# A change to a kernel

A Trainium2 kernel in raw Bass. Each change is traced through the code before it is run; then its result is given, and at the end why.

## The inputs

The reference program's inputs, by name, type and shape:

~~~text
x: float32 [64, 64, 256]
itok_B_0_15: int32 [64]
itok_B_6_14: int32 [64]
L0_cond_down_W: float32 [64, 256]
L0_cond_down_b: float32 [64]
L0_cond_up_W: float32 [256, 64]
L0_cond_up_b: float32 [256]
L0_cond_expert_W: float32 [16, 64, 64]
L0_cond_expert_b: float32 [16, 64]
L0_cond_domain_emb: float32 [16, 64]
L0_cond_ln_gamma: float32 [256]
L0_cond_ln_beta: float32 [256]
L1_cond_ln_g: float32 [256]
L1_cond_ln_b: float32 [256]
L1_cond_subj_emb: float32 [32, 64]
L1_cond_hyp_w1: float32 [64, 128]
L1_cond_hyp_b1: float32 [128]
L1_cond_hyp_w2: float32 [128, 128]
L1_cond_hyp_b2: float32 [128]
L1_cond_sty_w1: float32 [128, 64]
L1_cond_sty_b1: float32 [64]
L1_cond_sty_w2: float32 [64, 512]
L1_cond_sty_b2: float32 [512]
L1_cond_router_w: float32 [256, 8]
L1_cond_exp_w1: float32 [8, 256, 1024]
L1_cond_exp_b1: float32 [8, 1024]
L1_cond_exp_w2: float32 [8, 1024, 256]
L1_cond_exp_b2: float32 [8, 256]
~~~

## The kernel

This version passes the check below. Parts that the changes do not touch are left out, as marked.

~~~python
from contextlib import ExitStack
import concourse.bass as bass
from concourse import mybir
F32 = mybir.dt.float32
F16 = mybir.dt.float16
I32 = mybir.dt.int32
U32 = mybir.dt.uint32
ALU = mybir.AluOpType
ACT = mybir.ActivationFunctionType
AX = mybir.AxisListType.X
P = 128
ITEMS, T, D = 64, 64, 256
A, ADAPTERS = 64, 16
SUBJECTS, SE, SH = 32, 64, 128
EXPERTS, FF = 8, 1024
TOKENS = ITEMS * T
DC = D // P
FC = FF // P
GROUP = 512
GROUPS = TOKENS // GROUP
GT = GROUP // P
GI = GROUP // T
SUB = 2
SLOTS = SUB * P
TILES = (2 * TOKENS + EXPERTS * (SLOTS - 1)) // SLOTS
QUEUE = TOKENS + SLOTS
IDLE = EXPERTS * QUEUE
NONE_ROW = ADAPTERS
CHUNK = 1024
CHUNKS = 2 * EXPERTS * DC * FF // CHUNK
CUTS = CHUNKS // GROUPS
W2_AT = EXPERTS * DC * FF
LOOP_FROM = 2
STAGES = 4
WSCALE = 256.0
ROW_TOKEN, ROW_DIFF, ROW_FIRST, ROW = 2 * D, 2 * D + 2, 2 * D + 4, 2 * D + 8
LN_G, LN_B, HYP_B1, HYP_B2, STY_B2, B1 = 0, DC, 2 * DC, 2 * DC + 1, 2 * DC + 2, 4 * DC + 2
FEATURE_COLS = B1 + EXPERTS * FC
class At:
    def __init__(self, h, c=0):
        self.g = h * 2 + c
        self.par = c % 2
        self.half = h + c // 2
def wait(eng, sem, value):
    if not isinstance(value, int) or value > 0:
        eng.wait_ge(sem, value)
def wait_apart(eng, held, *waits):
    waits = [(sem, value if isinstance(value, int) else eng.to_reg(value)) for sem, value in waits]
    if not isinstance(waits[0][1], int):
        eng.wait_ge(held, 1)
    for sem, value in waits:
        wait(eng, sem, value)
def upto(g, n, most):
    return min(g + n, most) if isinstance(g, int) else g + n
def bcast(ap, axis, shape):
    return ap.unsqueeze(axis).broadcast_to(shape)
def spread(ap, partitions):
    return ap.partition_broadcast(partitions).rearrange("q o n -> q (o n)")
def build(nc, x, ids, subject_ids, down_w, down_b, up_w, up_b, adapter_w, adapter_b, domain_emb,
# ... lines 60 to 64 left out
    queues = nc.dram_tensor("queues", (IDLE + SLOTS, ROW // 2), U32, kind="Internal").ap()
    with ExitStack() as whole:
        def sem(name):
            return whole.enter_context(nc.semaphore(name))
        def keep(name, shape, dt):
            return whole.enter_context(nc.sbuf_tensor(name, shape, dt))
        w_high = keep("w_high", [P, CHUNKS * CHUNK], F16)
        w_low = keep("w_low", [P, CHUNKS * CHUNK], F16)
        feat = keep("feat", [P, FEATURE_COLS], F32)
        ident16 = keep("ident16", [P, P], F16)
        tile_expert = keep("tile_expert", [1, TILES], I32)
        tile_row = keep("tile_row", [1, TILES], I32)
        tile_expert_f = keep("tile_expert_f", [P, TILES], F32)
        banks = whole.enter_context(nc.psum_tensor("banks", [P, 8, 512], F32))
        dense(nc, sem, locals())
        experts(nc, sem, locals())
def dense(nc, sem, env):
# ... lines 82 to 87 left out
    w_high, w_low, feat, ident16, tile_expert, tile_row, tile_expert_f, banks = (
        env[n] for n in ("w_high", "w_low", "feat", "ident16", "tile_expert", "tile_row",
                         "tile_expert_f", "banks"))
    with ExitStack() as ctx:
        def sb(name, shape, dt=F32):
            return ctx.enter_context(nc.sbuf_tensor(name, shape, dt))
# ... lines 94 to 101 left out
        ab = sb("ab", [A, 2])
# ... lines 103 to 107 left out
        item_beta = sb("item_beta", [P, DC, ITEMS])
        item_add = sb("item_add", [P, A])
        h_rows = sb("h_rows", [P, 2, GT, ROW], F16)
# ... lines 111 to 153 left out
        def scr(rows, cols):
            at[0] += cols
            return scratch[0:rows, at[0] - cols:at[0]]
# ... lines 157 to 170 left out
        hy1 = scr(SH, ITEMS)
        hy2 = scr(SH, ITEMS)
        st1 = scr(SH // 2, ITEMS)
        style = scr(P, DC * ITEMS)
# ... lines 175 to 183 left out
        G = TILES * EXPERTS
        assert 3 * G + 2 * TILES + 8 * 16 + TOKENS // SLOTS * EXPERTS <= 2 * GT * D
        tabs = rb[:, :, :, :].rearrange("p a t d -> p (a t d)")
        def grid(k):
            return tabs[:, k * G:(k + 1) * G].rearrange("p (i e) -> p i e", e=EXPERTS)
        def line(k):
            return tabs[:, 3 * G + k * TILES:3 * G + (k + 1) * TILES]
        def per_expert(k):
            at = 3 * G + 2 * TILES + k * EXPERTS
            return tabs[:, at:at + EXPERTS]
        over = tabs[:, 3 * G + 2 * TILES + 8 * 16:3 * G + 2 * TILES + 8 * 16 + TOKENS // SLOTS * EXPERTS]
        def float_field(rows, at):
            return rows[:, :, at:at + 2].bitcast(F32).rearrange("p t o -> p (t o)")
        def token_field(rows, flat):
            field = rows[:, :, ROW_TOKEN:ROW_TOKEN + 2] if len(rows.shape) == 3 else rows[:, :, :, ROW_TOKEN:ROW_TOKEN + 2]
            return field.bitcast(I32).rearrange(flat)
# ... lines 200 to 207 left out
        early_loaded, late_loaded = sem("early_loaded"), sem("late_loaded")
        pool_consts, cleared_zero = sem("pool_consts"), sem("cleared_zero")
        rows_cleared, rows_numbered, filled = sem("rows_cleared"), sem("rows_numbered"), sem("filled")
        ids_float, hot_ready, select_done, select_copied = (
            sem("ids_float"), sem("hot_ready"), sem("select_done"), sem("select_copied"))
        net_done, net_ready, style_step, lnz_ready = (
            sem("net_done"), sem("net_ready"), sem("style_step"), sem("lnz_ready"))
# ... lines 215 to 235 left out
        scattered = [sem("scattered0"), sem("scattered1")]
        counted, counts_known, table_step = sem("counted"), sem("counts_known"), sem("table_step")
        N_EARLY, N_LATE = 8, 8
        N_POOL = 13
        SELECTS = A // 16
        def iterations(eng, body, first=LOOP_FROM, until=GROUPS // 2, after={}):
            for i in range(2 * first):
                body(At(i // 2, i % 2))
                if i in after:
                    after[i]()
            with eng.Fori(first, until) as h:
                body(At(h, 0))
                body(At(h, 1))
            for i in range(2 * until, GROUPS + 2):
                body(At(i // 2, i % 2))
        def back(i, n):
            if isinstance(i.g, int):
                g = i.g - n
                return At(g // 2, g % 2) if 0 <= g < GROUPS else None
            return At(i.half, i.par - n)
        def chunks(i):
            if isinstance(i.g, int) and i.g >= GROUPS:
                return []
            return [(i.g * CUTS + s, s) for s in range(CUTS)]
        def fill_queues(eng, first):
            with eng.Fori(first * EXPERTS // 2, (first + 1) * EXPERTS // 2) as e:
                count = eng.value_load(counts[0:1, bass.ds(e, 1)], min_val=0, max_val=TOKENS)
                eng.dma_start(queues[bass.ds(e * QUEUE + count, SLOTS)].rearrange("(s p) d -> p s d", p=P),
                              bcast(pad_row[:].bitcast(U32), 1, [P, SUB, ROW // 2])).then_inc(filled, 16)
        with nc.Block() as block:
            @block.sync
            def _(sp):
                def of(rows, g):
                    return rows[g] if isinstance(g, int) else rows[bass.ds(g, 1)].rearrange("o p t d -> (o p) t d")
                def load_x(i):
                    sp.dma_start(xb[:, i.par], of(x_rows, i.g)).then_inc(x_loaded[i.par], 16)
                def load_adapters(i):
                    wait(sp, adapt_done, i.g - 1)
                    sp.dma_start(wnow[:, i.par], wsel[:, bass.ds(i.g * GI * A, GI * A)]).then_inc(wnow_loaded[i.par], 16)
                def load_weights(i):
                    for q, slot in chunks(i):
                        wait(sp, w_low_ready, q - STAGES + 1)
                        src = expert_w[q] if isinstance(q, int) else expert_w[bass.ds(q, 1)].rearrange("o p c -> (o p) c")
                        sp.dma_start(stage[:, slot], src).then_inc(stage_loaded[slot], 16)
# ... lines 280 to 288 left out
                for dst, src in ((hw1, hyp_w1), (feat[:], feature), (hw2, hyp_w2), (sw1, sty_w1), (sw2, sty_w2),
                                 (g0[:], spread(gamma0, P)), (b0[:], spread(beta0, P)), (rw[:], router_w)):
                    sp.dma_start(dst, src).then_inc(late_loaded, 16)
                sp.wait_ge(select_copied, SELECTS)
                load_adapters(At(0, 0))
                sp.wait_ge(cleared_zero, 1)
                sp.dma_start(spare_rows, zero_out).then_inc(spare_stored, 16)
                sp.wait_ge(rows_numbered, 2)
                sp.dma_start(queues[IDLE:IDLE + SLOTS].rearrange("(s p) d -> p s d", p=P),
                             bcast(pad_row[:].bitcast(U32), 1, [P, SUB, ROW // 2])).then_inc(filled, 16)
                def body(i):
                    first = isinstance(i.g, int) and i.g == 0
                    if (s1 := back(i, 0)) is not None and not first:
                        load_adapters(s1)
                    if not first:
                        load_weights(i)
                    if (s2 := back(i, 1)) is not None:
                        if not isinstance(i.g, int) or i.g + 1 < GROUPS:
                            wait_apart(sp, ids_loaded, (up_done, s2.g + 1))
                            load_x(At(s2.half + 1, s2.par))
                        sp.wait_ge(x1_ready, s2.g + 1)
                        sp.dma_start(of(out_rows, s2.g), rb[:, s2.par]).then_inc(x1_stored[s2.par], 16)
# ... lines 311 to 318 left out
            def _(pool):
                def iota(dst, pattern, base=0, channel=0):
                    return nc.gpsimd.iota(dst, pattern, base=base, channel_multiplier=channel,
                                          allow_small_or_imprecise_dtypes=True)
# ... lines 323 to 348 left out
                def rstd(g, mv, mv_sem, rs, used_sem, ve_sem, rs_sem):
                    wait_apart(pool, select_copied, (mv_sem, g + 1), (used_sem, g))
                    nc.gpsimd.tensor_scalar(rs[:], mv[:, :, 1], 1e-5, None, ALU.add).then_inc(ve_sem, 1)
                    pool.wait_ge(ve_sem, g + 1)
                    nc.gpsimd.tensor_tensor(rs[:], rs[:], minus_half[:, 0:GT], ALU.pow).then_inc(rs_sem, 1)
                SENDS = [(t, k) for t in range(GT) for k in range(2)]
                def scatter(i, sends):
                    wait_apart(pool, select_copied, (slots_known, i.g + 1))
                    for t, k in sends:
                        nc.gpsimd.indirect_dma_start(
                            out=queues, out_offset=bass.IndirectOffsetOnAxis(ap=slot[:, i.par, t, k:k + 1], axis=0),
                            in_=h_rows[:, i.par, t, :].bitcast(U32), in_offset=None).then_inc(scattered[i.par], 16)
                def body(i):
                    s2, s3, s4 = back(i, 1), back(i, 2), back(i, 3)
                    if s2 is not None:
# ... lines 364 to 371 left out
                    if s4 is not None:
                        scatter(s4, SENDS[3:])
                pool.wait_ge(select_copied, SELECTS)
                iterations(pool, body)
                scatter(At(GROUPS // 2, -1), SENDS)
                for par in range(2):
                    pool.wait_ge(scattered[par], GROUPS // 2 * GT * 2 * 16)
            @block.tensor
            def _(pe):
                def item_rows():
                    pe.wait_ge(early_loaded, 16 * N_EARLY)
                    pe.wait_ge(hot_ready, 3)
                    nc.tensor.matmul(banks[0:ITEMS, 7, 0:A], hot_w[0:ADAPTERS], t_ab, start=True, stop=False)
                    nc.tensor.matmul(banks[0:ITEMS, 7, 0:A], hot_e, t_de, start=False, stop=True)
                    nc.tensor.matmul(banks[0:SE, 7, A:A + ITEMS], t_se, hot_s, start=True, stop=True).then_inc(net_done, 1)
                def select():
                    pe.wait_ge(table_loaded, 16)
                    for b in range(SELECTS):
                        wait(pe, select_copied, b - 1)
                        for k in range(8):
                            q = b * 8 + k
                            last = nc.tensor.matmul(banks[:, 4 + b % 2, k * ITEMS:(k + 1) * ITEMS],
                                                    table[:, q * 2 * A:(q + 1) * 2 * A], hot_w, start=True, stop=True)
                        last.then_inc(select_done, 1)
                def style_network():
                    pe.wait_ge(late_loaded, 16 * N_LATE)
                    for w, src, bank, n, k in ((hw1, se_sb, 4, SH, 1), (hw2, hy1, 5, SH, 2), (sw1, hy2, 4, SH // 2, 3)):
                        pe.wait_ge(net_ready, k + 1)
                        nc.tensor.matmul(banks[0:n, bank, 0:ITEMS], w, src, start=True, stop=True).then_inc(net_done, 1)
                    pe.wait_ge(net_ready, 5)
                    for c in range(2 * DC):
                        last = nc.tensor.matmul(banks[:, 5, c * ITEMS:(c + 1) * ITEMS], sw2[:, c * P:(c + 1) * P],
                                                st1, start=True, stop=True)
                    last.then_inc(net_done, 1)
                    pe.wait_ge(net_ready, 6)
                def into_features(i):
                    pe.wait_ge(x_loaded[i.par], (i.half + 1) * 16)
                    for c in range(DC):
                        wait(pe, hT_ready, (i.g - 2) * DC + (c + 1))
                        for t in range(GT):
                            last = nc.tensor.transpose(ps_x[:, c, t * P:(t + 1) * P],
                                                       xb[:, i.par, t, c * P:(c + 1) * P], ident[:])
                        last.then_inc(xT_done, 1)
                def adapter(i):
                    if isinstance(i.g, int) and i.g == 0:
                        item_rows()
                        pe.wait_ge(dom_row, 2)
                        pe.wait_ge(net_ready, 2)
                    wait_apart(pe, dom_row, (dom_ready, i.g))
                    wait(pe, place_ready, i.g - 2)
                    nc.tensor.matmul(ps_dom, item_add[:], bcast(ident[:, bass.ds(i.g * GI, GI)], 2, [P, GI, T]),
                                     start=True, stop=False)
                    wait(pe, logits_copied, i.g - 2)
                    for c in range(DC):
                        pe.wait_ge(xT_ready, i.g * DC + (c + 1))
                        last = nc.tensor.matmul(ps_down, dw[:, c, :], xT[:, c, :], start=(c == 0), stop=(c == DC - 1))
                    last.then_inc(down_done, 1)
                    if isinstance(i.g, int) and i.g == 0:
                        select()
                    wait_apart(pe, dom_row, (wnow_loaded[i.par], (i.half + 1) * 16), (act_ready, i.g + 1))
                    for b in range(GI):
                        last = nc.tensor.matmul(ps_dom[:, b * T:(b + 1) * T], wnow[:, i.par, b * A:(b + 1) * A],
                                                act[:, b * T:(b + 1) * T], start=False, stop=(b == GI - 1))
                    last.then_inc(adapt_done, 1)
                    pe.wait_ge(dom_ready, i.g + 1)
                    wait(pe, centred_ready, i.g * GT)
                    for t in range(GT):
                        nc.tensor.matmul(ps_u[:, t, :], dom[:, t * P:(t + 1) * P], uw[:], start=True, stop=False)
                        last = nc.tensor.matmul(ps_u[:, t, :], ident[:], xb[:, i.par, t, :], start=False, stop=True)
                    last.then_inc(up_done, 1)
                def route_and_back(i):
                    pe.wait_ge(h_ready, i.g + 1)
# ... lines 444 to 455 left out
                def normed_into_features(i):
                    pe.wait_ge(n_ready, i.g + 1)
                    pe.wait_ge(xT_ready, min(i.g + 2, GROUPS) * DC if isinstance(i.g, int) else (i.g + 2) * DC)
                    for c in range(DC):
                        for t in range(GT):
                            last = nc.tensor.transpose(ps_x[:, c, t * P:(t + 1) * P], nb[:, t, c * P:(c + 1) * P], ident[:])
                        last.then_inc(nT_done, 1)
                def rank(i):
                    pe.wait_ge(chosen_ready, i.g + 1)
                    pe.wait_ge(dom_ready, upto(i.g, 3, GROUPS))
                    wait(pe, sum_ready, i.g)
                    nc.tensor.matmul(ps_rank, earlier16[:], chosen[:], start=True, stop=False)
                    for n in range(1, GT):
                        nc.tensor.matmul(ps_rank[:, n:GT, :], ones16[:], chosen[:, 0:GT - n, :], start=False, stop=False)
                    for t in range(GT):
                        last = nc.tensor.matmul(ps_rank, ones16[:], bcast(chosen_sum[:, t, :], 1, [P, GT, EXPERTS]),
                                                start=False, stop=(t == GT - 1))
                    last.then_inc(rank_done, 1)
                pe.wait_ge(pool_consts, N_POOL)
                def body(i):
                    s1, s2, s3 = back(i, 0), back(i, 1), back(i, 2)
                    if s1 is not None:
                        into_features(s1)
                        adapter(s1)
                    if s3 is not None:
                        route_and_back(s3)
                    if s2 is not None:
                        normed_into_features(s2)
                    if s3 is not None:
                        rank(s3)
                iterations(pe, body, after={0: style_network})
                pe.wait_ge(sum_ready, GROUPS)
                for t in range(GT):
                    last = nc.tensor.matmul(banks[:, 6, 0:EXPERTS], ones16[:], chosen_sum[:, t, :],
                                            start=(t == 0), stop=(t == GT - 1))
                last.then_inc(counted, 1)
            @block.scalar
            def _(sc):
                def softplus():
                    sc.wait_ge(net_ready, 6)
                    nc.scalar.activation(absz, style, ACT.Abs).then_inc(style_step, 1)
                    sc.wait_ge(style_step, 1)
                    nc.scalar.activation(expz, absz, ACT.Exp, scale=-1.0).then_inc(style_step, 1)
                    sc.wait_ge(style_step, 2)
                    nc.scalar.activation(lnz, expz, ACT.Ln, bias=1.0).then_inc(lnz_ready, 1)
                def cut_high(i, some):
                    for q, slot in chunks(i)[some]:
                        sc.wait_ge(stage_loaded[slot], (i.g + 1) * 16)
                        nc.scalar.activation(w_high[:, bass.ds(q * CHUNK, CHUNK)], stage[:, slot], ACT.Copy,
                                             scale=WSCALE).then_inc(w_high_ready, 1)
                def features_out(i):
                    for c in range(DC):
                        sc.wait_ge(xT_done, i.g * DC + (c + 1))
                        wait(sc, down_done, i.g)
                        nc.scalar.activation(xT[:, c, :], ps_x[:, c, :], ACT.Copy).then_inc(xT_ready, 1)
                def activate(i):
                    sc.wait_ge(down_done, i.g + 1)
                    wait(sc, adapt_done, i.g)
                    if isinstance(i.g, int) and i.g == 0:
                        sc.wait_ge(early_loaded, 16 * N_EARLY)
                    nc.scalar.activation(act[:], ps_down, ACT.Gelu, bias=ab[:, 0:1]).then_inc(act_ready, 1)
                def adapted(i):
                    sc.wait_ge(adapt_done, i.g + 1)
                    wait(sc, up_done, i.g)
                    nc.scalar.activation(dom[0:A], ps_dom, ACT.Copy).then_inc(dom_ready, 1)
                def item_norm(i):
                    sc.wait_ge(aff_c_ready, (i.g + 1) * 3)
                    for b in range(GI):
                        v = hT[:, 0, b * T:(b + 1) * T]
                        last = nc.scalar.activation(v, v, ACT.Identity, scale=aff_a[:, 0, b:b + 1],
                                                    bias=aff_c[:, 0, b:b + 1])
                    last.then_inc(h_ready, 1)
                def logits(i):
                    sc.wait_ge(logits_done, i.g + 1)
                    wait(sc, top_at_ready, i.g)
                    nc.scalar.activation(lg[:], ps_lg, ACT.Copy).then_inc(logits_copied, 1)
                def high(i):
                    sc.wait_ge(back_done, i.g + 1)
                    if isinstance(i.g, int) and i.g == 0:
                        sc.wait_ge(rows_numbered, 2)
                    wait(sc, scattered[i.par], i.half * GT * 2 * 16)
                    nc.scalar.activation(h_rows[:, i.par, :, 0:D], ps_h, ACT.Copy).then_inc(high_ready, 1)
                def layer_norm(i):
                    sc.wait_ge(shift1_ready, i.g + 1)
                    wait(sc, nT_done, i.g * DC)
                    for t in range(GT):
                        last = nc.scalar.activation(nb[:, t, :], rb[:, i.par, t, :], ACT.Identity,
                                                    scale=rs1[:, t:t + 1], bias=shift1[:, t:t + 1])
                    last.then_inc(n_ready, 1)
                    if isinstance(i.g, int) and i.g == 0:
                        sc.wait_ge(spare_stored, 16)
                        sc.wait_ge(late_loaded, 16 * N_LATE)
                def scale_features(i):
                    for c in range(DC):
                        sc.wait_ge(nT_done, i.g * DC + (c + 1))
                        wait(sc, back_done, i.g)
                        nc.scalar.activation(hT[:, c, :], ps_x[:, c, :], ACT.Identity,
                                             scale=feat[:, LN_G + c:LN_G + c + 1],
                                             bias=feat[:, LN_B + c:LN_B + c + 1]).then_inc(hT_ready, 1)
                def body(i):
                    s1, s2, s3 = back(i, 0), back(i, 1), back(i, 2)
                    if s1 is not None:
                        features_out(s1)
                        cut_high(i, slice(0, 2))
                        activate(s1)
                        cut_high(i, slice(2, 3))
                        adapted(s1)
                    cut_high(i, slice(3, 4))
                    if s3 is not None:
                        item_norm(s3)
                    if s2 is not None:
                        layer_norm(s2)
                    if s3 is not None:
                        logits(s3)
                        high(s3)
                    if s2 is not None:
                        scale_features(s2)
                iterations(sc, body, after={1: softplus})
                sc.wait_ge(counts_known, 1)
                fill_queues(sc, 1)
            @block.vector
            def _(dve):
                V = nc.vector
                step = [0]
                def link(ins):
                    step[0] += 1
                    ins.then_inc(table_step, 1)
                    dve.wait_ge(table_step, step[0])
                V.memset(dom[A:A + 1, :], 1.0).then_inc(dom_row, 1)
                dve.wait_ge(ids_loaded, 32)
                dve.wait_ge(pool_consts, 1)
                link(V.tensor_copy(idf, ids_i))
                link(V.tensor_copy(sidf, sids_i))
                link(V.tensor_scalar(idc, idf, -1.0, float(NONE_ROW), ALU.max, ALU.min))
                link(V.tensor_scalar(hot_w, idc, 0.0, float(NONE_ROW + 1), ALU.is_lt, ALU.mult))
                link(V.tensor_tensor(idc, idc, hot_w, ALU.add))
                V.tensor_scalar(hot_w, idc, part_no[0:NONE_ROW + 1, 0:1], None, ALU.is_equal).then_inc(hot_ready, 1)
                link(V.tensor_scalar(idf, idf, 0.0, float(ADAPTERS - 1), ALU.max, ALU.min))
                V.tensor_scalar(hot_e, idf[0:ADAPTERS], part_no[0:ADAPTERS, 0:1], None, ALU.is_equal).then_inc(hot_ready, 1)
                link(V.tensor_scalar(sidf, sidf, 0.0, float(SUBJECTS - 1), ALU.max, ALU.min))
                V.tensor_scalar(hot_s, sidf, part_no[0:SUBJECTS, 0:1], None, ALU.is_equal).then_inc(hot_ready, 1)
                dve.wait_ge(net_done, 1)
                dve.wait_ge(pool_consts, N_POOL)
                V.tensor_copy(item_add[0:ITEMS], banks[0:ITEMS, 7, 0:A]).then_inc(dom_row, 1)
                V.tensor_copy(se_sb, banks[0:SE, 7, A:A + ITEMS]).then_inc(net_ready, 2)
                for b in range(SELECTS):
                    dve.wait_ge(select_done, b + 1)
                    for w in range(2):
                        last = V.tensor_copy(wsel_pairs[:, w, b * 8:(b + 1) * 8, :],
                                             banks[w * A:(w + 1) * A, 4 + b % 2, :].rearrange("a (q i) -> a q i", i=ITEMS))
                    last.then_inc(select_copied, 1)
                dve.wait_ge(rows_cleared, 7)
                V.tensor_copy(token_field(h_rows[:], "p a t o -> p a (t o)"), first_tokens).then_inc(rows_numbered, 1)
                V.tensor_copy(pad_row[:, ROW_TOKEN:ROW_TOKEN + 2].bitcast(I32), spare_no).then_inc(rows_numbered, 1)
                def style_network():
                    dve.wait_ge(late_loaded, 16 * N_LATE)
                    dve.wait_ge(net_done, 2)
                    V.tensor_scalar(hy1, banks[0:SH, 4, 0:ITEMS], feat[:, HYP_B1:HYP_B1 + 1], 0.0, ALU.add,
                                    ALU.max).then_inc(net_ready, 1)
                    dve.wait_ge(net_done, 3)
                    V.tensor_scalar(hy2, banks[0:SH, 5, 0:ITEMS], feat[:, HYP_B2:HYP_B2 + 1], None,
                                    ALU.add).then_inc(net_ready, 1)
                    dve.wait_ge(net_done, 4)
                    V.tensor_scalar(st1, banks[0:SH // 2, 4, 0:ITEMS], ab[:, 1:2], 0.0, ALU.add, ALU.max).then_inc(net_ready, 1)
                    dve.wait_ge(net_done, 5)
                    for c in range(DC):
                        V.tensor_scalar(style[:, c * ITEMS:(c + 1) * ITEMS], banks[:, 5, c * ITEMS:(c + 1) * ITEMS],
                                        feat[:, STY_B2 + c:STY_B2 + c + 1], None, ALU.add)
                    for c in range(DC):
                        last = V.tensor_scalar(item_beta[:, c, :], banks[:, 5, (DC + c) * ITEMS:(DC + c + 1) * ITEMS],
                                               feat[:, STY_B2 + DC + c:STY_B2 + DC + c + 1], None, ALU.add)
                    last.then_inc(net_ready, 1)
                def item_gammas():
                    dve.wait_ge(lnz_ready, 1)
                    gam = item_gamma[:].rearrange("p c i -> p (c i)")
                    link(V.scalar_tensor_tensor(gam, style, 0.0, lnz, ALU.max, ALU.add))
                    link(V.tensor_scalar(gam, gam, 1e-8, None, ALU.add))
                def moments_parts(src, stats, st_sem, used, g):
                    wait(dve, used, g)
                    for t in range(GT):
                        last = V.bn_stats(stats[:, t, :], src[:, t, :])
                    last.then_inc(st_sem, 1)
                def moments(stats, st_sem, mv, mv_sem, g):
                    wait_apart(dve, pool_consts, (st_sem, g + 1))
                    for t in range(GT):
                        last = V.bn_aggr(mv[:, t, :], stats[:, t, :])
                    last.then_inc(mv_sem, 1)
                def centre(i, t):
                    if t == 0:
                        dve.wait_ge(mv0_ready, i.g + 1)
                        wait(dve, x1_stored[i.par], i.half * 16)
                        wait(dve, n_ready, i.g - 1)
                    V.scalar_tensor_tensor(rb[:, i.par, t, :], ps_u[:, t, :], mv0[:, t, 0:1], g0[:], ALU.subtract,
                                           ALU.mult).then_inc(centred_ready, 1)
                def adapter_norm(i):
                    dve.wait_ge(rs0_ready, i.g + 1)
                    dve.wait_ge(centred_ready, (i.g + 1) * GT)
                    for t in range(GT):
                        v = rb[:, i.par, t, :]
                        last = V.scalar_tensor_tensor(v, v, rs0[:, t:t + 1], b0[:], ALU.mult, ALU.add)
                    last.then_inc(x1_ready, 1)
                def norm_shift(i):
                    dve.wait_ge(rs1_ready, i.g + 1)
                    wait(dve, n_ready, i.g)
                    V.scalar_tensor_tensor(shift1[:], mv1[:, :, 0], -1.0, rs1[:], ALU.mult, ALU.mult).then_inc(shift1_ready, 1)
                def item_parts(i, c):
                    dve.wait_ge(hT_ready, i.g * DC + (c + 1))
                    for b in range(GI):
                        last = V.bn_stats(statsT[:, c * GI + b, :], hT[:, c, b * T:(b + 1) * T])
                    last.then_inc(stT_ready, 1)
# ... lines 666 to 679 left out
                def item_scale(i, k):
# ... lines 681 to 692 left out
                    if k == 2:
                        V.tensor_tensor(aff_c[:], item_beta[:, :, items], aff_c[:], ALU.subtract).then_inc(aff_c_ready, 1)
                def item_norm_rest(i, add):
                    v = hT[:, 1, :].rearrange("p (b t) -> p b t", t=T)
                    if not add:
                        dve.wait_ge(aff_c_ready, i.g * 3 + 1)
                        V.tensor_tensor(v, v, bcast(aff_a[:, 1, :], 2, [P, GI, T]), ALU.mult).then_inc(scaled_ready, 1)
                    else:
                        dve.wait_ge(scaled_ready, i.g + 1)
                        dve.wait_ge(aff_c_ready, (i.g + 1) * 3)
                        V.tensor_tensor(v, v, bcast(aff_c[:, 1, :], 2, [P, GI, T]), ALU.add).then_inc(h_rest_ready, 1)
                def cut_low(i, some):
                    for q, slot in chunks(i)[some]:
                        dve.wait_ge(w_high_ready, q + 1)
                        w = bass.ds(q * CHUNK, CHUNK)
                        V.scalar_tensor_tensor(w_low[:, w], stage[:, slot], WSCALE, w_high[:, w], ALU.mult,
                                               ALU.subtract).then_inc(w_low_ready, 1)
                def best_two(i):
                    wait_apart(dve, pool_consts, (logits_copied, i.g + 1))
                    for t in range(GT):
                        last = V.max(top[:, t, :], lg[:, t, :])
                    last.then_inc(top_ready, 1)
                def their_experts(i):
                    wait_apart(dve, pool_consts, (top_ready, i.g + 1))
                    for t in range(GT):
                        last = V.max_index(top_at[:, t, :], top[:, t, :], lg[:, t, :])
                    last.then_inc(top_at_ready, 1)
                def choices(i):
                    dve.wait_ge(top_at_ready, i.g + 1)
                    V.tensor_copy(choice[:], top_at[:, :, 0:2]).then_inc(choice_ready, 1)
                def choice_masks(i):
                    dve.wait_ge(choice_ready, i.g + 1)
                    V.tensor_tensor(mask[:], bcast(expert_no[:].unsqueeze(1), 1, [P, GT, 2, EXPERTS]),
                                    bcast(choice[:], 3, [P, GT, 2, EXPERTS]), ALU.is_equal).then_inc(mask_ready, 1)
                def both_choices(i):
                    dve.wait_ge(mask_ready, i.g + 1)
                    V.tensor_tensor(chosen[:], mask[:, :, 0, :], mask[:, :, 1, :], ALU.add).then_inc(chosen_ready, 1)
                def low(i):
                    dve.wait_ge(high_ready, i.g + 1)
                    V.tensor_tensor(h_rows[:, i.par, :, D:2 * D], ps_h, h_rows[:, i.par, :, 0:D],
                                    ALU.subtract).then_inc(low_ready, 1)
                def row_fields(i):
                    dve.wait_ge(choice_ready, i.g + 1)
                    field = h_rows[:, i.par]
                    V.tensor_tensor(float_field(field, ROW_DIFF), top[:, :, 1], top[:, :, 0], ALU.subtract)
                    V.tensor_copy(float_field(field, ROW_FIRST), choice[:, :, 0])
                    tok = token_field(field, "p t o -> p (t o)")
                    V.tensor_scalar(tok, tok, float(2 * GROUP), None, ALU.add)
                def place_rows(i, k):
                    if k == 0:
                        dve.wait_ge(rank_done, i.g + 1)
                        V.tensor_tensor(place[:], ps_rank, bcast(queue_start[:], 1, [P, GT, EXPERTS]),
                                        ALU.add).then_inc(place_ready, 1)
                        V.tensor_tensor(chosen_sum[:], chosen_sum[:], chosen[:], ALU.add).then_inc(sum_ready, 1)
                    if k == 1:
                        dve.wait_ge(place_ready, i.g + 1)
                        V.tensor_tensor(mask[:], mask[:], bcast(place[:], 2, [P, GT, 2, EXPERTS]),
                                        ALU.mult).then_inc(picked_ready, 1)
                    if k == 2:
                        dve.wait_ge(picked_ready, i.g + 1)
                        V.tensor_reduce(slot_f[:], mask[:], AX, ALU.add).then_inc(slot_f_ready, 1)
                    if k == 3:
                        dve.wait_ge(slot_f_ready, i.g + 1)
                        V.tensor_copy(slot[:, i.par], slot_f[:]).then_inc(slots_known, 1)
                def body(i):
                    s1, s2, s3, s4 = (back(i, n) for n in range(4))
                    def step(group, work, *args):
                        if group is not None:
                            work(group, *args)
# ... lines 762 to 783 left out
                        moments_parts(rb[:, s2.par], stats1, st1_ready, rs1_ready, s2.g)
                    step(s3, item_scale, 0)
                    if s2 is not None:
                        moments(stats1, st1_ready, mv1, mv1_ready, s2.g)
                    step(s3, item_scale, 1)
                    step(s3, item_norm_rest, False)
                    step(s3, item_scale, 2)
                    if s1 is not None:
                        wait_apart(dve, pool_consts, (wnow_loaded[s1.par], (s1.half + 1) * 16))
                    cut_low(i, slice(0, 1))
                    step(s3, item_norm_rest, True)
                    step(s2, norm_shift)
                    cut_low(i, slice(1, 3))
                    step(s3, best_two)
                    cut_low(i, slice(3, 4))
                    step(s3, their_experts)
                    step(s3, choices)
                    step(s3, low)
                    step(s3, choice_masks)
                    step(s3, row_fields)
                    step(s3, both_choices)
                iterations(dve, body, after={0: style_network, 1: item_gammas})
                for k in range(4):
                    place_rows(At(GROUPS // 2, -1), k)
                GRID = [P, TILES, EXPERTS]
                count, ntiles, tile_end, tile_first, offset = (per_expert(k) for k in range(5))
                dve.wait_ge(counted, 1)
                for par in range(2):
                    dve.wait_ge(x1_stored[par], GROUPS // 2 * 16)
                dve.wait_ge(nT_done, GROUPS * DC)
                V.tensor_copy(counts[:], banks[0:1, 6, 0:EXPERTS]).then_inc(counts_known, 1)
                link(V.tensor_copy(count, banks[:, 6, 0:EXPERTS]))
                over_e = over.rearrange("p (e k) -> p e k", e=EXPERTS)
                OVER = [P, EXPERTS, TOKENS // SLOTS]
# ... lines 818 to 823 left out
                link(V.tensor_scalar(tile_expert_f[:], line(0), -1.0, None, ALU.add))
                V.tensor_copy(tile_expert[:], tile_expert_f[0:1])
                link(V.scalar_tensor_tensor(offset, tile_first, -float(SLOTS), queue_start[:], ALU.mult, ALU.add))
                link(V.tensor_tensor(grid(1), bcast(tile_expert_f[:], 2, GRID), bcast(expert_no[:], 1, GRID), ALU.is_equal))
# ... lines 828 to 833 left out
def experts(nc, sem, env):
    queues, out, exp_b2 = env["queues"], env["out"], env["exp_b2"]
    w_high, w_low, feat, ident16, tile_expert, tile_row, tile_expert_f, banks = (
        env[n] for n in ("w_high", "w_low", "feat", "ident16", "tile_expert", "tile_row",
                         "tile_expert_f", "banks"))
    with ExitStack() as ctx:
        def sb(name, shape, dt=F32):
            return ctx.enter_context(nc.sbuf_tensor(name, shape, dt))
# ... lines 842 to 863 left out
        PAIRS = FC // 2
        def ps_in(c):
            return banks[:, c // 2, (c % 2) * SLOTS:(c % 2 + 1) * SLOTS]
        def ps_rT(par):
            return banks[:, 4 + par, :].bitcast(F16)
        def ps_out(par):
            return banks[:, 6 + par, :].rearrange("p (s d) -> p s d", d=D)
        def part_of(par, s, k, c):
            return rows[:, par, s, k * D + c * P:k * D + (c + 1) * P]
        def field(par, place, dt):
            return rows[:, par, :, place:place + 2].bitcast(dt).rearrange("p s o -> p (s o)")
        def expert_of(eng, i):
            return eng.value_load(tile_expert[0:1, bass.ds(i.g, 1)], min_val=0, max_val=EXPERTS - 1)
        with nc.Block() as block:
            @block.sync
            def _(sp):
                def load(i):
                    row = sp.value_load(tile_row[0:1, bass.ds(i.g, 1)], min_val=0, max_val=IDLE)
                    wait(sp, rT_done, i.g - 1)
                    wait(sp, meta_taken, i.g - 1)
                    sp.dma_start(rows[:, i.par].bitcast(U32), queues[bass.ds(row, SLOTS)].rearrange("(s p) d -> p s d", p=P)
                                 ).then_inc(rows_loaded[i.par], 16)
                load(At(0, 0))
                load(At(0, 1))
                sp.dma_start(b2[:], spread(exp_b2, P)).then_inc(b2_loaded, 16)
                with sp.Fori(1, TILES // 2) as h:
                    load(At(h, 0))
                    load(At(h, 1))
                load(At(TILES // 2, 0))
            @block.gpsimd
            def _(pool):
                def add_rows(i):
                    for s in range(SUB):
                        wait_apart(pool, b2_loaded, (gated, i.g * SUB + s + 1), (added, (i.g * SUB + s) * 16))
                        nc.gpsimd.indirect_dma_start(
                            out=out, out_offset=bass.IndirectOffsetOnAxis(ap=token[:, i.par, s:s + 1], axis=0),
                            in_=yg[:, i.par, s, :], in_offset=None, compute_op=ALU.add).then_inc(added, 16)
                add_rows(At(0, 0))
# ... lines 902 to 907 left out
            @block.tensor
            def _(pe):
                def transpose_rows(i):
                    pe.wait_ge(rows_loaded[i.par], (i.half + 1) * 16)
                    wait(pe, rT_ready, i.g - 1)
                    for k in range(2):
                        for c in range(DC):
                            for s in range(SUB):
                                at = (k * DC + c) * SLOTS + s * P
                                last = nc.tensor.transpose(ps_rT(i.par)[:, at:at + P],
                                                           part_of(i.par, s, k, c), ident16[:])
                    last.then_inc(rT_done, 1)
                def layer_in(i):
                    e = expert_of(pe, i)
                    pe.wait_ge(rT_ready, i.g + 1)
                    for c in range(FC):
                        if c % 2 == 0:
                            wait(pe, hid_ready, (i.g - 1) * PAIRS + c // 2 + 1)
                        n = 0
                        for k in range(DC):
                            at = bass.ds(e * (DC * FF) + (k * FF + c * P), P)
                            for w, v in ((w_high, 0), (w_high, 1), (w_low, 0)):
                                last = nc.tensor.matmul(ps_in(c), w[:, at], rT[:, i.par, v, k, :],
                                                        start=(n == 0), stop=(n == 3 * DC - 1))
                                n += 1
                        if c % 2 == 1:
                            last.then_inc(in_done, 1)
                def layer_out(i):
                    e = expert_of(pe, i)
                    wait(pe, y_ready, i.g - 1)
                    for s in range(SUB):
                        n = 0
                        for c in range(FC):
                            if s == 0 and c % 2 == 0:
                                pe.wait_ge(split_low, i.g * PAIRS + c // 2 + 1)
                            at = bass.ds(e * (FC * D) + (W2_AT + c * D), D)
                            for w, v in ((w_high, hid_high), (w_high, hid_low), (w_low, hid_high)):
                                last = nc.tensor.matmul(ps_out(i.par)[:, s, :], v[:, i.par, c, s * P:(s + 1) * P],
                                                        w[:, at], start=(n == 0), stop=(n == 3 * FC - 1))
                                n += 1
                    last.then_inc(out_done, 1)
# ... lines 949 to 963 left out
            def _(sc):
                def bias_relu(i):
                    e = expert_of(sc, i)
                    for c in range(FC):
                        if c % 2 == 0:
                            sc.wait_ge(in_done, i.g * PAIRS + c // 2 + 1)
                            wait(sc, split_low, (i.g - 1) * PAIRS + c // 2 + 1)
                        last = nc.scalar.activation(hid[:, c, :], ps_in(c), ACT.Relu,
                                                    scale=1.0 / WSCALE, bias=feat[:, bass.ds(e * FC + (B1 + c), 1)])
                        if c % 2 == 1:
                            last.then_inc(hid_ready, 1)
                def choice_ratio(i):
                    sc.wait_ge(rows_loaded[i.par], (i.half + 1) * 16)
                    wait(sc, gate_ready, i.g)
                    nc.scalar.activation(ratio[:], field(i.par, ROW_DIFF, F32), ACT.Exp).then_inc(ratio_ready, 1)
                def times_gate(i):
                    sc.wait_ge(y_ready, i.g + 1)
                    sc.wait_ge(gate_ready, i.g + 1)
                    wait(sc, added, (i.g - 1) * SUB * 16)
                    for s in range(SUB):
                        nc.scalar.activation(yg[:, i.par, s, :], yb[:, s, :], ACT.Copy,
                                             scale=gate[:, i.par, s:s + 1]).then_inc(gated, 1)
# ... lines 986 to 1000 left out
            def _(dve):
                V = nc.vector
                def rows_out(i):
                    dve.wait_ge(rT_done, i.g + 1)
                    wait(dve, in_done, (i.g - 1) * PAIRS)
                    V.tensor_copy(rT[:, i.par].rearrange("p k c s -> p (k c s)"), ps_rT(i.par)).then_inc(rT_ready, 1)
                def split(i, pair):
                    n = i.g * PAIRS + pair + 1
                    dve.wait_ge(hid_ready, n)
                    wait(dve, out_done, i.g - 1)
                    s = slice(pair * 2, pair * 2 + 2)
                    V.tensor_copy(hid_high[:, i.par, s, :], hid[:, s, :]).then_inc(split_high, 1)
                    dve.wait_ge(split_high, n)
                    V.tensor_tensor(hid_low[:, i.par, s, :], hid[:, s, :], hid_high[:, i.par, s, :],
                                    ALU.subtract).then_inc(split_low, 1)
# ... lines 1016 to 1033 left out
                def add_bias(i):
                    e = expert_of(dve, i)
                    dve.wait_ge(out_done, i.g + 1)
                    wait(dve, gated, i.g * SUB)
                    for s in range(SUB):
                        last = V.scalar_tensor_tensor(yb[:, s, :], ps_out(i.par)[:, s, :], 1.0 / WSCALE,
                                                      b2[:, bass.ds(e * D, D)], ALU.mult, ALU.add)
                    last.then_inc(y_ready, 1)
                def splits(i):
                    for pair in range(PAIRS):
                        split(i, pair)
# ... lines 1045 to 1063 left out
def kernel(**inputs):
# ... lines 1065 to 1070 left out
    def columns(a):
        return a.reshape(-1, P).T
# ... lines 1073 to 1103 left out
    args = {name: nc.dram_tensor(name, a.shape, mybir.dt.from_np(a.dtype), kind="ExternalInput").ap()
            for name, a in arrays.items()}
    out = nc.dram_tensor("out", (TOKENS + P, D), F32, kind="ExternalOutput").ap()
# ... lines 1107 to 1110 left out
~~~

## The check

Each version is built for the chip and then run in the instruction-level simulator with its race detector on. The run must end, and the outputs must be finite and agree with the reference within bounds. A version can fail by a data race, a semaphore race, a deadlock, NaN or inf, wrong values, a read of memory that it has not written, or a refusal by the build. The simulator fills memory that was never written with NaN and refuses most reads of bytes that still belong to an earlier tile.

## Change 1, to the kernel above

~~~diff
--- before.py
+++ after.py
@@ -793,15 +793,14 @@
                     cut_low(i, slice(0, 1))
                     step(s3, item_norm_rest, True)
                     step(s2, norm_shift)
-                    cut_low(i, slice(1, 3))
+                    cut_low(i, slice(1, 4))
                     step(s3, best_two)
-                    cut_low(i, slice(3, 4))
                     step(s3, their_experts)
                     step(s3, choices)
-                    step(s3, low)
                     step(s3, choice_masks)
                     step(s3, row_fields)
                     step(s3, both_choices)
+                    step(s3, low)
                 iterations(dve, body, after={0: style_network, 1: item_gammas})
                 for k in range(4):
                     place_rows(At(GROUPS // 2, -1), k)
~~~

### Trace

1. Hunk list, all in DVE `body`.
 - `cut_low(i, slice(1, 3))` becomes `slice(1, 4)`, and the later `slice(3, 4)` call goes. This touches `stage`, `w_high`, `w_low`, `w_high_ready` and `w_low_ready`.
 - `low` moves from after `choices` to after `both_choices`. It touches `ps_h`, `h_rows[par, :, D:2*D]`, `high_ready` and `low_ready`.
 - In effect `choice_masks`, `row_fields` and `both_choices` now run before low's wait on `high_ready`.

2. Chunk 3 moved ahead of `best_two`: can it deadlock? CHUNKS = 2·8·2·1024/1024 = 32, GROUPS = 8 and CUTS = 4. At i.g = 4, q = 19 and the wait is `w_high_ready` >= 20. ACT issues `cut_high(i, slice(3, 4))` after `adapted(s1)` and before `item_norm(s3)`, hence before `logits(s3)`. The old order passed `best_two` on `logits_copied`, which already lay behind that cut.
 - `stage_loaded[3]` needs SP's `wait(sp, w_low_ready, q - STAGES + 1)` = 16, which is all earlier groups' cuts.
 - `adapted(s1)` needs `adapt_done` 5. PE's printed waits before it include `place_ready` 2 and `act_ready` 5, and none of them needs `best_two` or later of DVE iteration 4.
 - First trip: q = 3 needs `w_low_ready` 0. Last trip with chunks: q = 31 needs 28. At i.g >= 8 `chunks` is empty. The order of `w_low_ready` increments stays q-ascending, so this hunk closes.

3. Can `low` late starve anyone? `high(s3)` waits on `back_done`, `rows_numbered` (group 0) and `scattered`, and none comes from the three steps now in front of low. PE's `rank` needs `chosen_ready`, which now comes earlier. No printed line waits on `low_ready`; the body of `route_and_back` is partly left out and is not guessed at. No cycle appears in the printed lines.

4. Does the scatter still see the low half? `scatter` waits on `slots_known`, incremented by `place_rows` k = 3 for the same group in the next DVE iteration, after `low` on the same queue. The Trainium skill's PSUM page calls the VectorE queue strict FIFO, and k = 3 follows a chain of semaphore waits. This read stays behind the write.

5. `row_fields` moved ahead of a wait: what protected its writes? It writes `ROW_DIFF`, `ROW_FIRST` and the token field of `h_rows[:, i.par]`, and its only wait is `dve.wait_ge(choice_ready, i.g + 1)`. The earlier reader of those bytes is the indirect DMA `in_=h_rows[:, i.par, t, :]`, whose whole row includes the fields; it signals `scattered[i.par]`.
 - The printed waits on `scattered` are ACT's `wait(sc, scattered[i.par], i.half * GT * 2 * 16)` in `high`, and pool's at the very end.
 - In the old order DVE took that protection from `low`: `dve.wait_ge(high_ready, i.g + 1)` stood before `row_fields`.

6. Numbers. Groups 0 and 1 have no earlier scatter, so half = 0 waits for nothing. Group 2 has par 0 and half 1; `high` waits for `scattered[0]` >= 1·4·2·16 = 128, meaning all eight sends of group 0. Group 0 is s4 at iteration 3, so pool issues `SENDS[3:]` at the tail of that iteration. DVE reaches `row_fields(2)` in iteration 4, needing `choice_ready` 3.

7. Does `choice_ready` 3 imply the 128 by another path? It comes from `choices(2)`, behind `top_at_ready` 3, `top_ready` 3 and `logits_copied` 3. ACT runs `logits(s3)` and only then `high(s3)`, so `logits_copied` 3 precedes the `scattered` wait. The last `high_ready` DVE consumed was 2, for group 1, whose wait was on `scattered[1]`.
 - A pool result that DVE consumes in iteration 4 shows at most that the scatters were issued. The skill's DMA page makes only the full completion increment proof that a DMA is done.
 - Pool and DVE lines are partly left out; no printed wait there closes it.

8. Consequence: `V.tensor_scalar(tok, tok, float(2 * GROUP), ...)` adds 1024 in place to tokens that group 0's DMAs may still be reading, and the difference and first-expert fields are overwritten likewise. The same holds for every group from 2 to 7, the looped trips included (group 4 against group 2's 256).

9. Other moved steps. `choice_masks` rewrites `mask`, whose last user is `slot_f` on DVE in the same iteration, earlier. `both_choices` rewrites `chosen` after `place_rows` has met `rank_done`. Both close without `high_ready`.

10. Weighing: the merged cut is harmless and no cycle shows. The unordered pair is `row_fields(g)` writing against the scatter of group g-2 reading, which only the displaced `high_ready` wait ordered. It is met first at group 2, and a race detector should report it whatever the timing. Wrong token values would be secondary. The forecast is a data race on `h_rows`.

Verdict before the run: it fails with a data race (chance of passing: 6 in 100).

### Result

The version failed with a data race.

~~~text
RaceCondition: Single-core race (core 0)
WRITE(h_rows) without proper synchronization with prior op READ(h_rows) that updates scattered0 to 32, but this WRITE only waited on scattered0 >= 0. The prior op is SDMA packets on SWDGE queue 0 (qPoolDynamic) engines 0,1,2,3,4,5,6,7,8,9,10,11,12,13,14,15 (#1 on engine 0).
Prior Instruction I-283 :  PL DMACopy out=[dt.uint32@queues_set:[[260, 35072], [1, 260]]] in=[dt.uint32@h_rows_set:[[2080, 128], [1, 260]], dt.uint32@slot_set+1:[[16, 128], [1, 1]], R[Pool_last_index_281]] queue=qPoolDynamic mode=Copy oob_is_err=True cce_op=AluOpType.bypass single_packet=False ant_dge_precooked=False  update:S[scattered0]+=16
Current Instruction I-2063 : DVE TensorTensor wait:S[choice_ready]>=R[DVE_tmp_1873] out=[dt.float32@h_rows_set+257:[[2080, 128], [260, 4]]] in=[dt.float32@top_set+1:[[32, 128], [8, 4]], dt.float32@top_set:[[32, 128], [8, 4]]] op=AluOpType.subtract 
~~~

## Trying a fix

Steps 5 to 7 found it. I-283 is a send of group 0; I-2063 is `row_fields` writing `ROW_DIFF` (514 halves, hence `h_rows_set+257`) in parity 0, with `scattered0` known only as 0. `row_fields` must follow `low`; `choice_masks` and `both_choices` may stay ahead.

~~~diff
--- before.py
+++ after.py
@@ -799,7 +799,7 @@
                     step(s3, choices)
                     step(s3, choice_masks)
-                    step(s3, row_fields)
                     step(s3, both_choices)
                     step(s3, low)
+                    step(s3, row_fields)
                 iterations(dve, body, after={0: style_network, 1: item_gammas})
                 for k in range(4):
~~~

`low` again waits for `high_ready` before all three field writes, so the `scattered` counts of group g-2 are behind them. The merged cut and both early mask steps stay. `place_rows` with its `place_ready` wait still follows `row_fields` before the group's scatter. No wait or buffer is added. The remaining risk is `chosen_ready` now preceding `low`: a left-out PE line that relied on that order could expose `ps_h`, though `low_ready` likely guards it. Chance of passing: 90 in 100.

The patched version passed the check.

The run confirms that putting `row_fields` behind `low` closes the race with no new fault; the patched version was not run on a chip. It cures the fault and keeps the merged cut and both early mask steps, giving up only `row_fields` ahead of `high_ready`. That `row_fields` must follow `low` is too strict: a wait in `row_fields` for the full `scattered[i.par]` count of group g-2 would order the pair too. Where the looped `place_rows` stands, and what guards `ps_h` on PE, lie in left-out lines, so the try rests on them there.

## Why change 1 failed

The rule is that an engine may rewrite bytes that a DMA reads only when it is ordered after that DMA's completion, here by a wait for its full completion count; the message reports a write without that wait, and the DMA page of the Trainium skill states that only the full increment shows that data has landed. Before the change, ACT's `wait(sc, scattered[i.par], i.half * GT * 2 * 16)` in `high`, passed on through `high_ready`, protected these writes. A chip could be harmed too: a late scatter could send group 2's difference, first expert or token under group 0's slot. How often is not run.

The trace in hindsight. Steps 5 and 6 decided it.

Step 7 says of group 1 "whose wait was on `scattered[1]`"; group 1 has half 0, so the value is 0·4·2·16 = 0 and `wait` issues nothing, in line with step 6. The finding stands.

Steps 4 and 9 rest on left-out lines for where the looped `place_rows` is called. The result settles step 7's doubt: no unseen Pool or DVE line ordered the pair.

To carry over. When a step is moved ahead of another on the same engine, check whether its reads or writes relied on a wait inside the step passed over, here a `high_ready` wait that stood in for completion of the DMAs reading `h_rows`.
